# A change to a kernel

A Trainium2 kernel in Tile. Each change is traced through the code before it is run; then its result is given, and at the end why.

## The inputs

From the reference program:

~~~python
kernel_name = 'mk_gnn_preln_d1_gnn_r8_5a9f36'
_drawn_inputs = setup_inputs
def setup_inputs(seed: int=0):
    np.random.seed(seed)
    _w = jnp.asarray
    def _rec_inputs():
        import jax
        import jax.numpy as jnp
        _gk = jax.random.key(seed)
        x = -0.000202 + 1 * jax.random.normal(jax.random.fold_in(_gk, 1), (6250, 64), jnp.float32)
        src = jax.random.randint(jax.random.fold_in(_gk, 2), (200000,), 0, 6250, jnp.int32)
        dst = jax.random.randint(jax.random.fold_in(_gk, 3), (200000,), 0, 6250, jnp.int32)
        _o = jnp.argsort(dst, stable=True)
        src = src[_o]
        dst = dst[_o]
        return (x, src, dst)
    x, src, dst = _rec_inputs()
    def _L0_gnn_setup():
        import jax, jax.numpy as jnp
        import numpy as np
        N_NODES = 12500
        N_EDGES = 200000
        D = 64
        def _ngcf_conv(x, W1, W2, src, dst, n_nodes):
            ones = jnp.ones(src.shape[0], dtype=x.dtype)
            deg_out = jnp.clip(jax.ops.segment_sum(ones, src, num_segments=n_nodes), 1.0)
            deg_in = jnp.clip(jax.ops.segment_sum(ones, dst, num_segments=n_nodes), 1.0)
            norm = jax.lax.rsqrt(deg_out[src] * deg_in[dst])
            h_src = x[src]
            h_dst = x[dst]
            msg = (h_src @ W1 + h_src * h_dst @ W2) * norm[:, None]
            agg = jax.ops.segment_sum(msg, dst, num_segments=n_nodes)
            return x @ W1 + agg
        key = jax.random.key(seed)
        ks = jax.random.split(key, 8)
        s = 1.0 / np.sqrt(D)
        return {'x': jax.random.normal(ks[0], (N_NODES, D), dtype=jnp.float32), 'edge_src': jax.random.randint(ks[1], (N_EDGES,), 0, N_NODES, dtype=jnp.int32), 'edge_dst': jax.random.randint(ks[2], (N_EDGES,), 0, N_NODES, dtype=jnp.int32), 'W1_1': jax.random.normal(ks[3], (D, D), dtype=jnp.float32) * s, 'W2_1': jax.random.normal(ks[4], (D, D), dtype=jnp.float32) * s, 'W1_2': jax.random.normal(ks[5], (D, D), dtype=jnp.float32) * s, 'W2_2': jax.random.normal(ks[6], (D, D), dtype=jnp.float32) * s}
    _L0_gnn_all = _L0_gnn_setup()
    _L0_gnn_in = {k: v for k, v in _L0_gnn_all.items() if k in ('W1_1', 'W2_1', 'W1_2', 'W2_2')}
    del _L0_gnn_all
    return {'x': x, 'src': src, 'dst': dst, 'L0_gnn_W1_1': _L0_gnn_in['W1_1'], 'L0_gnn_W2_1': _L0_gnn_in['W2_1'], 'L0_gnn_W1_2': _L0_gnn_in['W1_2'], 'L0_gnn_W2_2': _L0_gnn_in['W2_2']}
def setup_inputs(seed=0):
    import zlib
    import numpy as np
    out = dict(_drawn_inputs(seed))
    spreads = {}
    factors = {}
    for name, (base, spread) in spreads.items():
        noise = np.random.default_rng([zlib.crc32(name.encode()), seed]).standard_normal(out[name].shape)
        drawn = base * np.exp(spread * noise) if base else spread * noise
        out[name] = jnp.asarray(drawn.astype(out[name].dtype))
    for name, factor in factors.items():
        out[name] = (out[name] * factor).astype(out[name].dtype)
    return out
~~~

## The kernel

This version passes the check below. Parts that the changes do not touch are left out, as marked.

~~~python
from contextlib import ExitStack
import numpy as np
import concourse.bass as bass
import concourse.tile as tile
from concourse import mybir
from concourse.bass import ds
from concourse._compat import with_exitstack
F32 = mybir.dt.float32
F16 = mybir.dt.float16
BF16 = mybir.dt.bfloat16
FP8 = mybir.dt.float8e5
FP8C = mybir.dt.float8e4
I32 = mybir.dt.int32
I16 = mybir.dt.int16
U8 = mybir.dt.uint8
AF = mybir.ActivationFunctionType
OP = mybir.AluOpType
AX = mybir.AxisListType
PSUM = bass.MemoryType.PSUM
DRAM = bass.MemoryType.DRAM
P = 128
N, D, E = 6250, 64, 200000
EPS = 1e-5
NB = -(-N // P)
NP = NB * P
NFULL, NREST = divmod(N, P)
WD = 3
CW = 10
GC = 4
GW = CW * GC
BG = 3
BW = BG * GW
BD = BW * WD
NW = -(-N // WD)
NBLK = -(-NW // BW)
NCH = -(-NW // CW)
NGRP = -(-NCH // GC)
LASTW = NCH * CW - (NBLK - 1) * BW
NPB = NBLK - 1
WIDE = [BW] * (NPB - 1) + [NW - (NPB - 1) * BW]
COLS = [w * WD for w in WIDE]
RES = (0, NPB - 3, NPB - 2, NPB - 1)
SLOT = P
EP = E + SLOT
NQ = 4
PE_ = 125
EC = E // (NQ * PE_)
E0 = PE_ * EC
TABS = ((1, 4), (2, 8), (NQ, NBLK))
TLEN = [k * E0 for k, _ in TABS[:-1]] + [EP]
NR = E // EC
HC = 7
NHC = NB // HC
GEN_ACT, CNT_ACT = 8, 3
FB = 18
LOADS = 3, 5
PAD = P - BW
XW = NBLK * BW + PAD
MAGIC = 1.5 * 2.0**23
assert NQ * PE_ * EC == E and NB % HC == 0 and COLS[-1] <= 512
NWD = -(-NB // 4)
NL, NH = CW * 32, CW * NWD
NG = NL + NH
ONE = 2.0**6
UNIT = 2.0**-9
MANY = 0x00F0F0F0
LO = 2.0**11
S1 = 2.0**12
HMAX = 28672.0
EXPO = 0x7F800000
_C32 = {}
_w = 0
for _n, _k in (("vcol", NBLK), ("frow", len(TABS)), ("sel", BG * P), ("shift", BW), ("corner", BW),
               ("utri", BW), ("ident", P), ("iota", 512), ("offs", NBLK), ("pidx", 1)):
    _C32[_n] = (_w, _w + _k)
# ... lines 76 to 79 left out
XA = 3 * BW + PAD
def _constants():
    c = np.zeros((P, _C32W), np.float32)
    def put(name):
        a, b = _C32[name]
        return c[:, a:b]
    p = np.arange(P)
    r, q = p // 32, p % 32
# ... lines 88 to 113 left out
    )
    return c, m
@with_exitstack
def tile_fast(ctx, tc, io, bad_i):
    nc = tc.nc
    x, src, dst, w1_1, w2_1, w1_2, w2_2, c32_d, c16_d, out = io
    const = ctx.enter_context(tc.tile_pool(name="const", bufs=1))
    resp = ctx.enter_context(tc.tile_pool(name="resp", bufs=1))
    dram = ctx.enter_context(tc.tile_pool(name="dram", bufs=1, space=DRAM))
    i0 = _C32["ident"][0]
    c32 = [None, const.tile([P, _C32W - i0], F32, name="c32b")]
    def cc(name, rows=P):
        a, b = _C32[name]
        return c32[0][:rows, a:b] if b <= i0 else c32[1][:rows, a - i0 : b - i0]
    ones = const.tile([P, P], F32, name="ones")
    nc.gpsimd.memset(ones, 1.0)
    warm = const.tile([P, 1], BF16, name="warm")
    ones_b = const.tile([P, 1], BF16, name="ones_b")
    nc.gpsimd.memset(ones_b, 1.0)
    w12 = [const.tile([P, D], F32, name=f"w12_{k}") for k in range(2)]
    r_in = const.tile([P, NB], F32, name="r_in")
    r_io = const.tile([P, NB], F32, name="r_io")
    r_out = const.tile([P, NB], F32, name="r_out")
    dstk = const.tile([P, NBLK], F32, name="dstk")
    ysel = const.tile([P, 1], I32, name="ysel")
    s2 = const.tile([P, 1], F32, name="s2")
    undo = const.tile([P, 1], F32, name="undo")
    part = const.tile([P, 1], F32, name="part")
    nc.gpsimd.memset(part[:D], 1.0)
    nc.gpsimd.memset(part[D:], 1.0 / LO)
    HT = resp.tile([P, NP], F32, name="HT")
    resident = {b: resp.tile([P, NB, WIDE[b]], I32, name=f"res{b}") for b in RES}
    turns = {(NPB - k) % 2: resident[NPB - k] for k in (2, 3)}
    keep = ctx.enter_context(tc.tile_pool(name="keep", bufs=1, side="right"))
    Ad = {b: dram.tile([P, NB, WIDE[b]], I32, name=f"A{b}") for b in range(NPB) if b not in RES}
    tabs = [dram.tile([3 * n, 1], I32, name=f"tab{k}") for k, n in enumerate(TLEN)]
    degd = dram.tile([NBLK * BD, 1], F32, name="degd")
    yd = [dram.tile([P * NB, P], F16, name=f"yd{k}") for k in range(2)]
    def kp(ins):
        return tc.keep_in_program_order(ins)
    def rsqrt(pool, r, v, n):
        t = pool.tile([P, n], F32, name="nt")
        nc.vector.reciprocal(t, v)
        nc.scalar.activation(r, t, AF.Sqrt)
        nc.vector.tensor_mul(t, r, r)
        nc.vector.tensor_mul(t, t, v)
        nc.vector.tensor_scalar(t, t, -0.5, 1.5, op0=OP.mult, op1=OP.add)
        nc.vector.tensor_mul(r, r, t)
    sr, sp = ExitStack(), ExitStack()
    with ExitStack() as st:
        st.enter_context(tc.manual_schedule(engines={mybir.EngineType.Pool}))
        featp = st.enter_context(tc.tile_pool(name="featp", bufs=FB))
        cp = st.enter_context(tc.tile_pool(name="cp", bufs=3))
        sm = st.enter_context(tc.tile_pool(name="sm", bufs=1))
        lp = keep
        xp = st.enter_context(tc.tile_pool(name="xp", bufs=2))
        ps_m = sp.enter_context(tc.tile_pool(name="ps_m", bufs=1, space=PSUM, side="right"))
        ps_d = sp.enter_context(tc.tile_pool(name="ps_d", bufs=1, space=PSUM, side="right"))
        ps_g = st.enter_context(tc.tile_pool(name="ps_g", bufs=3, space=PSUM))
        ps_a = st.enter_context(tc.tile_pool(name="ps_a", bufs=3, space=PSUM))
        feats = {}
        cnt_in = sm.tile([BW, 2, NBLK], F32, name="cnt_in")
        run_i = sm.tile([BW, NBLK], I32, name="run_i")
        vnext = sm.tile([BW, NBLK], F32, name="vnext")
        vhalf = sm.tile([BW, NBLK], F32, name="vhalf")
        idx = sm.tile([P, NBLK, BG], I32, name="idx")
        nrep = sm.tile([P, NBLK, BG], F32, name="nrep")
        s_n = sm.tile([BW, 2, NBLK + 1], F32, name="s_n")
        nxt = sm.tile([BW, NBLK], F32, name="nxt")
        uns = lp.tile([P, NQ + len(TABS)], F32, name="uns")
        mg = sm.tile([P, GC, NG], BF16, name="mg")
        base = sm.tile([BW, NBLK], F32, name="base")
        ridx = sm.tile([BW, NBLK], I32, name="ridx")
        acc = ps_d.tile([P, NB], F32, name="acc")
        acc_x = lp.tile([P, NB], F32, name="acc_x")
        hp_ = sr.enter_context(tc.tile_pool(name="hp_", bufs=1, side="right"))
        h = hp_.tile([P, NB, D], F32, name="h")
        at = {}
        def when(c, fn, *a):
            at.setdefault(c, []).append((fn, a))
        scr = resident[NPB - 1].rearrange("p h w -> p (h w)")
        used = {}
        def carve(t, words):
            a = used.get(id(t), 0)
            used[id(t)] = a + words
            assert a + words <= t.shape[1]
            return t[:, a : a + words].bitcast(I32)
        dst_i, src_i = (
            carve(HT, NQ * EC)[:PE_].rearrange("p (q c) -> p q c", q=NQ) for _ in range(2)
# ... lines 203 to 213 left out
        after = sm.tile([PE_, NQ], I32, name="after")
# ... lines 215 to 217 left out
        samp_i = sm.tile([PE_, NQ, 1], I32, name="samp_i")
        c32[0] = sm.tile([P, i0], F32, name="c32a")
        v1 = _C32["frow"][1]
        nc.sync.dma_start(out=samp_i, in_=dstv[:, :, EC - 1 :])
        nc.scalar.dma_start(out=v16[:, :XA], in_=c16_d[:PE_, GC * NG :])
        nc.sync.dma_start(out=dst_i[:, 0], in_=dstv[:, 0])
        nc.scalar.dma_start(out=c32[0][:, :v1], in_=c32_d[:, :v1])
        nc.sync.dma_start(out=src_i[:, 0], in_=srcv[:, 0])
        nc.sync.dma_start(out=c32[0][:, v1:_C32A], in_=c32_d[:, v1:_C32A])
        nc.sync.dma_start(
            out=mg, in_=c16_d[:, : GC * NG].rearrange("p (r k) -> p r k", r=GC).bitcast(BF16)
        )
        nc.sync.dma_start(out=c32[1], in_=c32_d[:, i0:])
        nc.sync.dma_start(out=dst_i[:, 1:], in_=dstv[:, 1:])
        nc.sync.dma_start(out=src_i[:, 1:], in_=srcv[:, 1:])
        nc.sync.dma_start(out=c32[0][:, _C32A:], in_=c32_d[:, _C32A:i0])
        PARTS = ((0, 3), (3, 8), (8, 13), (13, NBLK))
        LESS = max(b1 - b0 for b0, b1 in PARTS) * BW + PAD
        less = carve(scr, NQ * LESS // 2)[:PE_].bitcast(BF16)
        less = less.rearrange("p (q w) -> p q w", q=NQ)
        for b0, b1 in PARTS[1:]:
            nc.gpsimd.iota(
                v16[:, b0 * BW + PAD : b1 * BW + PAD],
                pattern=[[WD, (b1 - b0) * BW]],
                base=WD * (b0 * BW + PAD), channel_multiplier=0,
            )
        tails = sm.tile([3, SLOT], I32, name="tails")
        nc.gpsimd.memset(tails, 0)
        nc.gpsimd.memset(s_n[:, 0, NBLK:], float(E))
        nc.gpsimd.memset(s_n[:, 1, NBLK:], 0.0)
        nc.gpsimd.memset(uns, 0.0)
        tabv = [t.rearrange("(f e) one -> f (e one)", f=3) for t in tabs]
        nc.sync.dma_start(out=tabv[-1][:, E:], in_=tails)
        samp = sm.tile([PE_, NQ], F32, name="samp")
        cnts, cns = {}, {}
        def rows_a(b0, b1):
# ... lines 254 to 259 left out
            cnt = ps_a.tile([P, NBLK], F32, name="pa")
# ... lines 261 to 270 left out
        def rows_b(b0, b1):
            c = cnts.pop(b0)[:BW, b0:b1]
            nc.vector.tensor_scalar(ridx[:, b0:b1], c, float(NR - 1), None, op0=OP.min)
            nc.vector.tensor_scalar(
                base[:, b0:b1], c, float(NR - 1), float(EC), op0=OP.min, op1=OP.mult
            )
            nc.vector.tensor_scalar(
                base[:, b0:b1], base[:, b0:b1], EC / 2.0, None, op0=OP.add
            )
        drows = dst.rearrange("(r c) -> r c", c=EC)
        def search(b):
            row = rows[b % 3][:BW]
            nc.gpsimd.indirect_dma_start(
                out=row,
                out_offset=None,
# ... lines 286 to 288 left out
            cn = sm.tile([BW, 1], F32, name="cn", bufs=4)
# ... lines 290 to 293 left out
        def searched(b):
            nc.vector.scalar_tensor_tensor(
                s_n[:, 0, b : b + 1], cns.pop(b), 0.5, base[:, b : b + 1], op0=OP.mult, op1=OP.add
            )
        def windows(b0, b1):
            n = b1 - b0
            pn = ps_m.tile([BW, NBLK], F32, name="m")
# ... lines 301 to 310 left out
            pr = ps_m.tile([P, BG, 2, NBLK], F32, name="m")
# ... lines 312 to 320 left out
            lo = 0
            for k, (pieces, hi) in enumerate(TABS):
                u, v = max(lo, b0), min(hi, b1)
                lo = hi
# ... lines 325 to 333 left out
        def runs(b):
            row = xp.tile([BW, SLOT], I32, name="run", bufs=6)
            nc.gpsimd.indirect_dma_start(
                out=row,
                out_offset=None,
# ... lines 339 to 341 left out
            for k, v in enumerate((cc("vcol", BW), vnext)):
                hit = xp.tile([BW, SLOT], BF16, name="below")
# ... lines 344 to 347 left out
        def fields(q):
# ... lines 349 to 356 left out
            def affine(o, i, m, c):
                return nc.scalar.activation(o, i, AF.Copy, scale=m, bias=c)
            hb, ha, lb, la, pw = (wk[k] for k in ("hb", "ha", "lb", "la", "pw"))
            pin = kp if q else lambda ins: ins
            pin(affine(t0, d, 1.0 / WD, -1.0 / WD))
            pin(ts_(hb, s, 7, 3, op0=OP.arith_shift_right, op1=OP.bitwise_and))
# ... lines 363 to 377 left out
        def put(q, k):
            kp(
                nc.sync.dma_start(
                    out=tabv[k][:, q * E0 : (q + 1) * E0].rearrange("f (p c) -> p f c", p=PE_),
                    in_=fts[q % 2],
                )
            )
        def mask(b):
            for g in range(b * BG, min((b + 1) * BG, NGRP)):
                fh = feats[g].bitcast(BF16).rearrange("p (e two) -> p e two", two=2)[:, :, 0]
                nc.vector.scalar_tensor_tensor(
                    fh, cc("iota")[:, :SLOT], nrep[:, b, g % BG : g % BG + 1], fh,
                    op0=OP.is_lt, op1=OP.mult,
                )
        def gather(b):
            for g in range(b * BG, min((b + 1) * BG, NGRP)):
                feats[g] = featp.tile([P, SLOT], I32, name="feat")
                nc.gpsimd.indirect_dma_start(
                    out=feats[g],
                    out_offset=None,
                    in_=tabs[[b < hi for _, hi in TABS].index(True)],
                    in_offset=bass.IndirectOffsetOnAxis(
                        ap=idx[:, b, g % BG : g % BG + 1], axis=0
                    ),
                )
        def order():
            for q in range(NQ):
                row = hit
                nc.vector.scalar_tensor_tensor(
                    row[:, : EC - 1], dst_i[:, q, : EC - 1], 0.0, dst_i[:, q, 1:],
                    op0=OP.add, op1=OP.is_gt, accum_out=uns[:PE_, q : q + 1],
                )
            row = hit
            nc.vector.scalar_tensor_tensor(
                row[:, :NQ], dst_i[:, :, EC - 1], 0.0, after,
                op0=OP.add, op1=OP.is_gt, accum_out=uns[:PE_, NQ : NQ + 1],
            )
        def far():
            lo = 0
            for k, (_, hi) in enumerate(TABS[:-1]):
                nc.vector.tensor_scalar(
                    hit[:BW, lo:hi], s_n[:, 0, lo:hi], float(TLEN[k] - SLOT), None,
                    op0=OP.is_gt, op1=OP.add, accum_out=uns[:BW, NQ + 1 + k : NQ + 2 + k],
                )
                lo = hi
        def load_rest():
            rows_ec = dst.rearrange("(r c) -> r c", c=EC)
            for q in range(NQ):
                n = PE_ if q < NQ - 1 else PE_ - 1
                r0 = q * PE_ + 1
                nc.scalar.dma_start(out=after[:n, q : q + 1], in_=rows_ec[r0 : r0 + n, :1])
            nc.scalar.dma_start(
                out=after[PE_ - 1 :, NQ - 1 : NQ], in_=dst[E - 1 :].rearrange("(r c) -> r c", c=1)
            )
            for k, (a, b) in enumerate(((w1_1, w2_1), (w1_2, w2_2))):
                nc.scalar.dma_start(out=w12[k][:D], in_=a)
                nc.scalar.dma_start(out=w12[k][D:], in_=b)
        def all_fields(q):
            for _ in fields(q):
                pass
        def rows_below(b0, b1):
            rows_a(b0, b1)
            rows_b(b0, b1)
        nc.gpsimd.tensor_scalar(vhalf, cc("vcol", BW), -0.5, None, op0=OP.add)
        nc.gpsimd.tensor_scalar(vnext, cc("vcol", BW), 1.0, None, op0=OP.add)
        with tc.manual_schedule(
            engines={mybir.EngineType.DVE, mybir.EngineType.Activation}
# ... lines 445 to 464 left out
        for b in range(3, NBLK):
            for k, fn in enumerate((search, searched)):
                when(max(0, 6 * (b - 5)) + k, fn, b)
        for c, b0, b1 in ((2, 2, 5), (28, 5, 9), (60, 9, 13), (100, 13, NBLK)):
# ... lines 469 to 473 left out
        for b in range(2, NBLK):
            last = min(BG * b + BG - 1, NGRP - 1)
            c = (0, 0, 3, 14)[b] if b < 4 else max(12 * b - 20, GC * (last - FB + 1) + 4)
            when(c, gather, b)
            when(GC * BG * b - 6, mask, b)
# ... lines 479 to 481 left out
        when(104, far)
        when(76, order)
        mean = lp.tile([P, NB], F32, name="mean")
        var = lp.tile([P, NB], F32, name="var")
        rstd = lp.tile([P, NB], F32, name="rstd")
        oh_lo = lp.tile([P, P], BF16, name="oh_lo")
        oh_hi = lp.tile([P, NB], BF16, name="oh_hi")
        od_lo = lp.tile([P, P], F32, name="od_lo")
        od_hi = lp.tile([P, NB], F32, name="od_hi")
        total = lp.tile([P, 1], F32, name="total")
        root = lp.tile([P, NB], F32, name="root")
        def scales():
            wa = xp.tile([P, D], F32, name="wa")
# ... lines 495 to 497 left out
            pb = ps_m.tile([P, D], F32, name="m")
            nc.tensor.matmul(pb, ones, wa, start=True, stop=True)
            t = lp.tile([P, 1], F32, name="top")
# ... lines 501 to 507 left out
            nc.vector.tensor_scalar(undo, t, 2.0**-14 / UNIT, None, op0=OP.mult)
        def over_d(v, k, n=HC):
            return v[:, k * HC : k * HC + n].unsqueeze(2).to_broadcast([P, n, D])
        xall = HT.rearrange("p (t b d) -> p t b d", t=2, d=D)
        def load_x(k):
            full = min(HC, NFULL - k * HC)
            if full < HC:
                nc.gpsimd.memset(xall[:, 0, NFULL, :], 0.0)
                kp(nc.sync.dma_start(out=xall[:NREST, 0, NFULL, :], in_=x[NFULL * P :]))
            kp(
                nc.sync.dma_start(
                    out=xall[:, 0, k * HC : k * HC + full, :],
                    in_=x[k * HC * P : (k * HC + full) * P].rearrange("(b p) d -> p b d", p=P),
                )
            )
        def ln_a(k):
            s = slice(k * HC, (k + 1) * HC)
            xt = xall[:, 0, s, :]
            nc.vector.tensor_reduce(mean[:, s], xt, AX.X, OP.add)
            nc.vector.tensor_scalar(mean[:, s], mean[:, s], 1.0 / D, None, op0=OP.mult)
            nc.gpsimd.tensor_tensor(h[:, s, :], xt, over_d(mean, k), op=OP.subtract)
            sq = xall[:, 1, s, :]
            nc.scalar.activation(sq, h[:, s, :], AF.Square)
            nc.vector.tensor_reduce(var[:, s], sq, AX.X, OP.add)
        def ln_b():
            nc.vector.tensor_scalar(var, var, 1.0 / D, EPS, op0=OP.mult, op1=OP.add)
            rsqrt(lp, rstd, var, NB)
        def ln_c(k):
            s = slice(k * HC, (k + 1) * HC)
            nc.gpsimd.tensor_scalar(h[:, s, :], h[:, s, :], 0.0, None, op0=OP.max)
            nc.gpsimd.tensor_tensor(h[:, s, :], h[:, s, :], over_d(rstd, k), op=OP.mult)
        def excess_a():
            ex = lp.tile([BW, NBLK], F32, name="ex")
# ... lines 541 to 543 left out
            pe = ps_m.tile([P, 2, NBLK], F32, name="m")
            nc.tensor.matmul(pe[:BW, 0, :], cc("utri", BW), ex, start=True, stop=True)
            nc.tensor.matmul(pe[:, 1, :], ones[:BW], ex, start=True, stop=True)
            a = lp.tile([P, NBLK], F32, name="scan_a")
            b = lp.tile([P, NBLK], F32, name="scan_b")
# ... lines 549 to 556 left out
            upto = lp.tile([BW, NBLK], F32, name="upto")
            nc.vector.tensor_tensor(upto, pe[:BW, 0, :], a[:BW], op=OP.add)
            nc.vector.tensor_tensor(upto, upto, pe[:BW, 1, :], op=OP.subtract)
            val = lp.tile([BW, NBLK + 1], F32, name="val")
            nc.vector.memset(val[:, NBLK:], 0.0)
            nc.vector.tensor_tensor(val[:, :NBLK], nxt, upto, op=OP.subtract)
            pv = ps_m.tile([BW, NBLK], F32, name="m")
            nc.tensor.matmul(pv, cc("shift", BW), val[:, :NBLK], start=True, stop=False)
            nc.tensor.matmul(pv, cc("corner", BW), val[:, 1:], start=False, stop=True)
            step = lp.tile([BW, NBLK], F32, name="step")
            nc.vector.tensor_tensor(step, pv, val[:, :NBLK], op=OP.subtract)
            return upto, val, step
        def excess_m(b):
            box["m", b] = m = xp.tile([BW, P], F32, name="past", bufs=5)
            nc.vector.tensor_scalar(
                m, cc("iota", BW)[:, :P], box["ex"][0][:, b : b + 1], None, op0=OP.is_ge
            )
        def excess_b(b):
            upto, val, step = box["ex"]
            if b == 0:
                box["pk"] = ps_m.tile([P, 1], F32, name="m")
                nc.tensor.matmul(box["pk"], ones[:1], val[:1, :1], start=True, stop=False)
            nc.tensor.matmul(
                box["pk"], box.pop(("m", b)), step[:, b : b + 1],
                start=False, stop=(b == NBLK - 1),
            )
        def excess_c():
            ev = lp.tile([P, 2], F32, name="ev")
            nc.vector.tensor_copy(ev[:, :1], box["pk"])
            nc.vector.tensor_tensor(ev[:, 1:], cc("pidx"), total, op=OP.is_lt)
            e_f = lp.tile([P, 1], F32, name="e_f")
            nc.vector.tensor_tensor(e_f, ev[:, :1], cc("pidx"), op=OP.add)
            nc.vector.tensor_tensor(e_f, e_f, ev[:, 1:], op=OP.mult)
            e_i = lp.tile([P, 1], I32, name="e_i")
# ... lines 591 to 593 left out
            both = lp.tile([P, 2], I32, name="both")
            for k, a in enumerate((src, dst)):
                nc.gpsimd.indirect_dma_start(
                    out=both[:, k : k + 1],
                    out_offset=None,
# ... lines 599 to 601 left out
            lohi = lp.tile([P, 2, 2], I32, name="lohi")
            nc.vector.tensor_scalar(lohi[:, :, 0], both, 7, None, op0=OP.arith_shift_right)
            nc.vector.tensor_scalar(lohi[:, :, 1], both, P - 1, None, op0=OP.bitwise_and)
            lf = lp.tile([P, 2, 2], F32, name="lf")
# ... lines 606 to 614 left out
            px = ps_m.tile([P, NB], F32, name="m")
# ... lines 616 to 621 left out
            d1 = lp.tile([P, 1], F32, name="d1")
# ... lines 623 to 625 left out
        def deg_in_a():
            d3 = lp.tile([BW, NBLK, WD], F32, name="d3")
            off = lp.tile([BW, NBLK], F32, name="off")
# ... lines 629 to 636 left out
            )
            nc.sync.dma_start(
                out=degd.rearrange("(b w j) one -> w b (j one)", w=BW, j=WD), in_=d3
            )
        def deg_in_b():
            dn = lp.tile([NB, P], F32, name="dn")
            nc.sync.dma_start(out=dn, in_=degd[:NP].rearrange("(b p) one -> b (p one)", p=P))
            pd = ps_m.tile([P, NB], F32, name="m")
            nc.tensor.matmul(pd, dn, cc("ident", NB)[:, :NB], start=True, stop=False)
            nc.tensor.matmul(pd, od_lo, od_hi, start=False, stop=True)
            v = lp.tile([P, NB], F32, name="deg")
            nc.vector.tensor_scalar(v, pd, 1.0, None, op0=OP.max)
            rsqrt(lp, r_in, v, NB)
            nc.vector.tensor_mul(root, v, r_in)
        box = {}
        for k in range(NHC):
            when(84 + 2 * k, load_x, k)
            when(108 + 5 * k, ln_a, k)
        when(146, ln_b)
        for k in range(NHC):
            when(150 + 4 * k, ln_c, k)
        when(80, scales)
# ... lines 659 to 665 left out
        def gen(c):
            g, r = divmod(c, GC)
            f2 = feats[g].bitcast(BF16).rearrange("p (e two) -> p e two", two=2)
            pg = ps_g.tile([P, NG], F32, name="pg")
            nc.tensor.matmul(pg[:, :NL], f2[:, :, 1], mg[:, r, :NL], start=True, stop=True)
            nc.tensor.matmul(pg[:, NL:], f2[:, :, 0], mg[:, r, NL:], start=True, stop=True)
            gt = cp.tile([P, NG], I32, name="gt")
            if c % 8 < GEN_ACT:
                nc.scalar.activation(gt, pg, AF.Relu)
            else:
                nc.vector.tensor_scalar(gt, pg, 0.0, None, op0=OP.max)
            g8 = gt.bitcast(FP8)
            return (
                g8[:, : 4 * NL].rearrange("p (w k) -> p w k", w=CW),
                g8[:, 4 * NL :].rearrange("p (w k) -> p w k", w=CW)[:, :, :NB],
            )
        def store(b, k, blk):
            s = slice(k * HC, (k + 1) * HC)
            kp(nc.sync.dma_start(out=Ad[b][:, s, :], in_=blk[:, s, :]))
        AHEAD = 2
        made = {}
        blk = None
        for c in range(-AHEAD, NCH):
            if c + AHEAD < NCH:
                made[c + AHEAD] = gen(c + AHEAD)
            if c < 0:
                continue
            for fn, a in at.pop(c, ()):
                fn(*a)
            lt, jt = made.pop(c)
            b, cb = divmod(c, BW // CW)
            if cb == 0:
                pb = min(b, NPB - 1)
                w0 = (b - pb) * BW
                blk = resident.get(pb)
                if blk is None:
                    blk = turns[b % 2]
                if b == NBLK - 1:
                    assert BW + LASTW >= WIDE[-1]
            pa = ps_a.tile([P, CW, NB], F32, name="pa")
            for w in range(CW):
                l, m = lt[:, w], jt[:, w]
                nc.tensor.matmul(pa[:, w, :], l, m, start=True, stop=True)
                nc.tensor.matmul(
                    acc, l, m, start=(c == 0 and w == 0), stop=(c == NCH - 1 and w == CW - 1)
                )
            nw = min(CW, WIDE[pb] - w0 - cb * CW)
            to = blk[:, :, w0 + cb * CW : w0 + cb * CW + nw].rearrange("p h w -> p w h")
            if c % 8 < (CNT_ACT if c > 8 else 1):
                nc.scalar.activation(to, pa[:, :nw], AF.Copy, scale=ONE)
            else:
                nc.vector.tensor_scalar(to, pa[:, :nw], ONE, None, op0=OP.mult)
            if pb in Ad and cb == BW // CW - 1:
                for k in range(NHC):
                    when(c + 1 + k, store, b, k, blk)
        assert not at
    def pool(name, bufs, space=bass.MemoryType.SB, side="left"):
        return ctx.enter_context(
            tc.tile_pool(name=name, bufs=bufs, space=space, side=side, reuse_waits="tile")
        )
    yp = pool("yp", 1)
    ys = [yp.tile([P, NB, P], F16, name=f"y{k}") for k in "AB"]
# ... lines 728 to 730 left out
    ps_p = pool("ps_p", 3, PSUM)
    ps_w = pool("ps_w", 2, PSUM)
    seen = yp.tile([P, HC * BW], I32, name="seen")
    deg = lp.tile([P, NB], F32, name="do_f")
    nc.vector.scalar_tensor_tensor(deg, acc, ONE, acc_x, op0=OP.mult, op1=OP.add)
    sp.close()
    ps_t = pool("ps_t", 2, PSUM, side="right")
    d_i = lp.tile([P, NB], I32, name="do_i")
    nc.vector.tensor_scalar(d_i, deg, 2.0**25, None, op0=OP.min)
    dout = lp.tile([P, NB], F32, name="dout")
    nc.vector.tensor_reduce(
        dout, d_i.bitcast(U8).rearrange("p (b k) -> p b k", k=4)[:, :, :WD], AX.X, OP.add
    )
    degv = lp.tile([P, NB], F32, name="deg")
    nc.vector.tensor_scalar(degv, dout, 1.0, None, op0=OP.max)
    rsqrt(lp, r_out, degv, NB)
    r_sc = lp.tile([P, NB], F32, name="r_sc")
    nc.vector.tensor_scalar(r_sc, r_out, S1, None, op0=OP.mult)
    def split(to, y, n):
        nc.scalar.copy(to[:, :, :D], y)
        rest = zp.tile([P, HC, D], F32, name="rest")[:, :n]
        nc.vector.tensor_tensor(rest, y, to[:, :, :D], op=OP.subtract)
        nc.scalar.activation(to[:, :, D:], rest, AF.Copy, scale=LO)
    def put_y(layer, s):
        nc.gpsimd.dma_start(
            out=yd[layer].rearrange("(p b) d -> p b d", p=P)[:, s, :], in_=ys[layer][:, s, :]
        )
    def first_y(k):
        s = slice(k * HC, (k + 1) * HC)
        y = hp_.tile([P, HC, D], F32, name="y", bufs=2)
        (nc.vector if k == 0 else nc.gpsimd).tensor_tensor(
            y, h[:, s, :], over_d(r_sc, k), op=OP.mult
        )
        split(ys[0][:, s, :], y, HC)
        put_y(0, s)
    def other_scales():
        nc.vector.tensor_mul(r_io, r_in, r_out)
        nc.vector.tensor_scalar(r_io, r_io, s2, None, op0=OP.mult)
    def turn(b0):
        n = min(4, NB - b0)
        hp = zp.tile([P, 4, P], F32, name="h2")
        nc.vector.tensor_tensor(
            hp[:, :n, :D],
            h[:, b0 : b0 + n, :],
            root[:, b0 : b0 + n].unsqueeze(2).to_broadcast([P, n, D]),
            op=OP.mult,
        )
        nc.scalar.copy(hp[:, :n, D:], h[:, b0 : b0 + n, :])
        pt = ps_t.tile([P, 4 * P], F32, name="pt")
        for i in range(n):
            nc.tensor.transpose(pt[:, i * P : (i + 1) * P], hp[:, i, :], cc("ident"))
        nc.scalar.copy(HT[:, b0 * P : (b0 + n) * P], pt[:, : n * P])
    def all_placed():
        chk = lp.tile([P, 4], F32, name="chk")
# ... lines 785 to 791 left out
        pc = ps_w.tile([P, 4, D], F32, name="pw")[:, 0, :4]
        nc.tensor.matmul(pc, ones, chk, start=True, stop=True)
        bd = lp.tile([P, 5], F32, name="bd")
# ... lines 795 to 798 left out
        bs = lp.tile([P, 1], F32, name="bs")
# ... lines 800 to 802 left out
    def gather_y(layer):
        yx[layer] = exq.tile([P, P], F16, name="yx")
        nc.gpsimd.indirect_dma_start(
            out=yx[layer],
            out_offset=None,
            in_=yd[layer],
            in_offset=bass.IndirectOffsetOnAxis(ap=ysel[:, :1], axis=0),
        )
    acc_p = {}
    def counts(layer, b, h0, h1, i):
        if b in resident:
            return resident[b][:, h0:h1, :]
        k = 0 if len(loads) == 1 else int(i % sum(LOADS) >= LOADS[0])
        a = loads[k].tile([P, HC, BW], I32, name="ld")[:, : h1 - h0, :]
        nc.sync.dma_start(out=a, in_=Ad[b][:, h0:h1, :])
        return a
    def look(a):
        n, w = a.shape[1], a.shape[2]
        v = seen[:, : n * w].rearrange("p (h w) -> p h w", w=w)
        nc.vector.tensor_tensor(v, v, a, op=OP.bitwise_or)
    def products(layer, b, h0, h1, a):
        if h0 == 0:
            acc_p[layer, b] = ps_p.tile([P, 512], F32, name="pp")
        a8 = a.bitcast(FP8C).rearrange("p h (w j) -> p h w j", j=4)
        o = acc_p[layer, b][:, : COLS[b]].rearrange("p (w j) -> p w j", j=WD)
        for hi in range(h0, h1):
            nc.tensor.matmul(
                o, ys[layer][:, hi, :], a8[:, hi - h0, :, :WD], start=(hi == 0), stop=False
            )
    def extra(layer, b):
        n = COLS[b]
        xe = exq.tile([P, COLS[-1]], F16, name="xe")
        nc.vector.tensor_scalar(
            xe[:, :n], cc("iota")[:, :n], dstk[:, b : b + 1], UNIT,
            op0=OP.is_equal, op1=OP.mult,
        )
        nc.tensor.matmul(acc_p[layer, b][:, :n], yx[layer], xe[:, :n], start=False, stop=True)
    def combine_z(layer, b):
        n = COLS[b]
        pp = acc_p.pop((layer, b))
        sw = zp.tile([P, COLS[-1]], F32, name="sw")
        nc.scalar.activation(sw[:D, :n], pp[D:, :n], AF.Copy, scale=1.0 / LO)
# ... lines 845 to 848 left out
        z = HT[:, b * BD : b * BD + n]
        for s, op in ((slice(0, D), OP.add), (slice(D, P), OP.mult)):
            nc.vector.scalar_tensor_tensor(
                z[s], sw[s, :n], undo[s] if layer else 1.0 / (S1 * UNIT), z[s],
                op0=OP.mult, op1=op,
            )
    left = {l: {c: set() for c in range(NB)} for l in range(2)}
    for l in range(2):
        for b in range(NPB):
            for c in range(b * BD // P, -(-(b * BD + COLS[b]) // P)):
                left[l][c].add(b)
    def chunks(layer, b):
        cs = []
        for c, bs in left[layer].items():
            if b in bs:
                bs.discard(b)
                if not bs:
                    cs.append(c)
        assert cs == list(range(cs[0], cs[-1] + 1)) and len(cs) <= 4
        return cs
    def over(v, c, n):
        return v[:, c : c + n].unsqueeze(2).to_broadcast([P, n, D])
    pend = {}
    def combine_w(layer, b):
        cs = chunks(layer, b)
        c0, n = cs[0], len(cs)
        pw = ps_w.tile([P, 4, D], F32, name="pw")
        for i, c in enumerate(cs):
            nc.tensor.matmul(
                pw[:, i, :], HT[:, c * P : (c + 1) * P], w12[layer], start=True, stop=True
            )
        if layer == 1:
            xo = zp.tile([P, 4, D], F32, name="xo")
            o = zp.tile([P, 4, D], F32, name="o")
            full = min(n, NFULL - c0)
            for t, a, ld in ((xo, x, True), (o, out, False)):
                if not ld:
                    nc.vector.tensor_tensor(o[:, :n], pw[:, :n], over(r_in, c0, n), op=OP.mult)
                    nc.vector.tensor_tensor(o[:, :n], o[:, :n], xo[:, :n], op=OP.add)
                dv = a[c0 * P : (c0 + full) * P].rearrange("(b p) d -> p b d", p=P)
                if ld:
                    if full < n:
                        nc.vector.memset(xo[:, full, :], 0.0)
                        nc.gpsimd.dma_start(out=xo[:NREST, full, :], in_=a[NFULL * P :])
                    nc.gpsimd.dma_start(out=xo[:, :full], in_=dv)
                else:
                    if full < n:
                        nc.sync.dma_start(out=a[NFULL * P :], in_=o[:NREST, full, :])
                    (nc.gpsimd if full == n else nc.sync).dma_start(out=dv, in_=o[:, :full])
            return
        h2 = zp.tile([P, 4, P], F32, name="h2")
        nc.scalar.activation(h2[:, :n, :D], pw[:, :n], AF.Relu)
        nc.vector.tensor_tensor(h2[:, :n, D:], h2[:, :n, :D], over(r_in, c0, n), op=OP.mult)
        y = zp.tile([P, 4, D], F32, name="o")
        nc.vector.tensor_tensor(y[:, :n], h2[:, :n, :D], over(r_io, c0, n), op=OP.mult)
        s = slice(c0, c0 + n)
        split(ys[1][:, s, :], y[:, :n], n)
        put_y(1, s)
        pend[b] = h2, cs
    def combine_t(b):
        h2, cs = pend.pop(b)
        c0, n = cs[0], len(cs)
        pt = ps_t.tile([P, 4 * P], F32, name="pt")
        for i in range(n):
            nc.tensor.transpose(pt[:, i * P : (i + 1) * P], h2[:, i, :], cc("ident"))
        nc.scalar.copy(HT[:, c0 * P : (c0 + n) * P], pt[:, : n * P])
    seq, last = [], {}
    order = [NPB - 1] + list(range(NPB - 1))
    for l in range(2):
        for b in order:
            n = HC if COLS[b] == BD else HC * BD // COLS[b]
            seq += [(l, b, h, min(h + n, NB)) for h in range(0, NB, n)]
            last[l, b] = len(seq) - 1
    todo = {}
    def later(i, fn, *a):
        todo.setdefault(i, []).append((fn, a))
    later(NHC, other_scales)
    later(NHC, gather_y, 0)
    for (l, b), i in last.items():
        lag = (2, 4)[l] if b == order[0] else 0
        later(i + lag, extra, l, b)
        later(i + max(lag + 1, 2), combine_z, l, b)
        later(i + max(lag + 2, 3), combine_w, l, b)
        if l == 0:
            later(i + max(lag + 2, 3) + 1, combine_t, b)
            if b == order[-1]:
                later(i + 4, gather_y, 1)
                later(i + 8, all_placed)
    c = order[0] * BD // P // 4 * 4
    firsts = list(range(c, NB, 4)) + list(range(0, c, 4))
    for k, c in enumerate(firsts):
        later(NHC + 1 + 2 * k, turn, c)
    def more_loads():
        sr.close()
        loads.append(pool("loadq", LOADS[1], side="right"))
    later(NHC + 1 + 2 * len(firsts), more_loads)
    nc.gpsimd.memset(seen, 0)
    for i in range(len(seq) + 8):
        if i < NHC:
            first_y(i)
        if i < len(seq):
            a = counts(*seq[i], i)
            products(*seq[i], a)
            if seq[i][0] == 0:
                look(a)
        for fn, a in todo.pop(i, ()):
            fn(*a)
    assert not todo
@with_exitstack
def tile_any(ctx, tc, io):
    nc = tc.nc
    x, src, dst, w1_1, w2_1, w1_2, w2_2, c32_d, c16_d, out = io
    TN = 512
    NT = -(-NP // TN)
    NC = E // PE_
    sb = ctx.enter_context(tc.tile_pool(name="any_sb", bufs=1))
    wk = ctx.enter_context(tc.tile_pool(name="any_wk", bufs=2))
    ps = ctx.enter_context(tc.tile_pool(name="any_ps", bufs=2, space=PSUM))
    dram = ctx.enter_context(tc.tile_pool(name="any_dram", bufs=1, space=DRAM))
    iota = sb.tile([P, TN], F32, name="iota")
    ident = sb.tile([P, P], F32, name="ident")
    for t, k in ((iota, "iota"), (ident, "ident")):
        nc.sync.dma_start(out=t, in_=c32_d[:, _C32[k][0] : _C32[k][1]])
    ws = []
    for k, w in enumerate((w1_1, w2_1, w1_2, w2_2)):
        t = sb.tile([D, D], F32, name=f"w{k}")
        nc.sync.dma_start(out=t, in_=w)
        ws.append(t)
    src_i = sb.tile([PE_, NC], I32, name="src_i")
    dst_i = sb.tile([PE_, NC], I32, name="dst_i")
    nc.sync.dma_start(out=src_i, in_=src.rearrange("(p c) -> p c", p=PE_))
    nc.sync.dma_start(out=dst_i, in_=dst.rearrange("(p c) -> p c", p=PE_))
    dst_f = sb.tile([PE_, NC], F32, name="dst_f")
    nc.vector.tensor_copy(dst_f, dst_i)
    x_sb = sb.tile([P, NB, D], F32, name="x_sb")
    nc.vector.memset(x_sb[:, NFULL, :], 0.0)
    nc.sync.dma_start(
        out=x_sb[:, :NFULL, :], in_=x[: NFULL * P].rearrange("(b p) d -> p b d", p=P)
    )
    nc.sync.dma_start(out=x_sb[:NREST, NFULL, :], in_=x[NFULL * P :])
    def rsqrt(r, v):
        t = wk.tile([P, NB], F32, name="nt")
        nc.vector.reciprocal(t, v)
        nc.scalar.activation(r, t, AF.Sqrt)
        nc.vector.tensor_mul(t, r, r)
        nc.vector.tensor_mul(t, t, v)
        nc.vector.tensor_scalar(t, t, -0.5, 1.5, op0=OP.mult, op1=OP.add)
        nc.vector.tensor_mul(r, r, t)
    deg = {}
    for k in ("src", "dst"):
        deg[k] = sb.tile([P, NB], F32, name=f"deg_{k}")
        nc.vector.memset(deg[k], 0.0)
    with tc.For_i(0, NC, 1) as c:
        for k, t in (("src", src_i), ("dst", dst_i)):
            col = wk.tile([PE_, 1], I32, name="col")
            nc.vector.tensor_copy(col, t[:, ds(c, 1)])
            dig = wk.tile([PE_, 2], I32, name="dig")
            nc.vector.tensor_scalar(dig[:, :1], col, P - 1, None, op0=OP.bitwise_and)
            nc.vector.tensor_scalar(dig[:, 1:], col, 7, None, op0=OP.arith_shift_right)
            dgf = wk.tile([PE_, 2], F32, name="dgf")
            nc.vector.tensor_copy(dgf, dig)
            lo = wk.tile([PE_, P], BF16, name="lo")
            hi = wk.tile([PE_, NB], BF16, name="hi")
            nc.vector.tensor_scalar(lo, iota[:PE_, :P], dgf[:, :1], None, op0=OP.is_equal)
            nc.vector.tensor_scalar(hi, iota[:PE_, :NB], dgf[:, 1:], None, op0=OP.is_equal)
            pd = ps.tile([P, NB], F32, name="pd")
# ... lines 1015 to 1017 left out
    for k in ("src", "dst"):
        r[k] = sb.tile([P, NB], F32, name=f"r_{k}")
        nc.vector.tensor_scalar(deg[k], deg[k], 1.0, None, op0=OP.max)
        rsqrt(r[k], deg[k])
    def over(v, b=0, n=NB):
        return v[:, b : b + n].unsqueeze(2).to_broadcast([P, n, D])
    h = sb.tile([P, NB, D], F32, name="h")
    y = sb.tile([P, NB, D], F32, name="y")
    mean = wk.tile([P, NB], F32, name="mean")
    var = wk.tile([P, NB], F32, name="var")
    rstd = wk.tile([P, NB], F32, name="rstd")
    nc.vector.tensor_reduce(mean, x_sb, AX.X, OP.add)
    nc.vector.tensor_scalar(mean, mean, 1.0 / D, None, op0=OP.mult)
    nc.vector.tensor_tensor(h, x_sb, over(mean), op=OP.subtract)
    nc.vector.tensor_mul(y, h, h)
    nc.vector.tensor_reduce(var, y, AX.X, OP.add)
    nc.vector.tensor_scalar(var, var, 1.0 / D, EPS, op0=OP.mult, op1=OP.add)
    rsqrt(rstd, var)
    nc.vector.tensor_scalar(h, h, 0.0, None, op0=OP.max)
    nc.vector.tensor_tensor(h, h, over(rstd), op=OP.mult)
    T = sb.tile([D, NT * TN], F32, name="T")
    table = dram.tile([NP, D], F32, name="table")
    for layer in range(2):
        nc.vector.tensor_tensor(y, h, over(r["src"]), op=OP.mult)
        nc.sync.dma_start(out=table.rearrange("(b p) d -> p b d", p=P), in_=y)
        nc.vector.memset(T, 0.0)
        with tc.For_i(0, NC, 1) as c:
            col = wk.tile([PE_, 1], I32, name="col")
            nc.vector.tensor_copy(col, src_i[:, ds(c, 1)])
            dcl = wk.tile([PE_, 1], F32, name="dcl")
            nc.vector.tensor_copy(dcl, dst_f[:, ds(c, 1)])
            rows = wk.tile([PE_, D], F32, name="rows")
            nc.gpsimd.indirect_dma_start(
                out=rows, out_offset=None, in_=table,
                in_offset=bass.IndirectOffsetOnAxis(ap=col[:, :1], axis=0),
            )
            for k in range(NT):
                oh = wk.tile([PE_, TN], F32, name="oh")
                nc.vector.tensor_scalar(oh, iota[:PE_], dcl, None, op0=OP.is_equal)
                nc.vector.tensor_scalar(dcl, dcl, -float(TN), None, op0=OP.add)
                pw = ps.tile([D, TN], F32, name="pw")
# ... lines 1059 to 1061 left out
        for b in range(NB):
            c = slice(b * P, (b + 1) * P)
            pt = ps.tile([D, P], F32, name="pd")
            nc.tensor.transpose(pt, h[:, b, :], ident)
            ht = wk.tile([D, P], F32, name="ht")
            nc.vector.tensor_copy(ht, pt)
            hw = wk.tile([D, P], F32, name="hw")
            nc.vector.tensor_mul(hw, T[:, c], ht)
            p1 = ps.tile([P, D], F32, name="p1")
            p2 = ps.tile([P, D], F32, name="pw")
            nc.tensor.matmul(p1, ht, ws[2 * layer], start=True, stop=True)
            nc.tensor.matmul(p2, T[:, c], ws[2 * layer], start=True, stop=False)
            nc.tensor.matmul(p2, hw, ws[2 * layer + 1], start=False, stop=True)
            t = wk.tile([P, D], F32, name="t")
            nc.vector.tensor_tensor(
                t, p2, r["dst"][:, b : b + 1].to_broadcast([P, D]), op=OP.mult
            )
            nc.vector.tensor_tensor(t, t, p1, op=OP.add)
            if layer == 0:
                nc.scalar.activation(h[:, b, :], t, AF.Relu)
                continue
            nc.vector.tensor_tensor(t, t, x_sb[:, b, :], op=OP.add)
            n = P if b < NFULL else NREST
            nc.sync.dma_start(out=out[b * P : b * P + n], in_=t[:n])
@with_exitstack
def kernel_body(ctx, tc, *io):
    nc = tc.nc
    flag = ctx.enter_context(tc.tile_pool(name="flag", bufs=1))
    bad_i = flag.tile([1, 1], I32, name="bad_i")
    tile_fast(tc, io, bad_i)
    bad = nc.values_load(
        bad_i, min_val=0, max_val=1 << 24,
        skip_runtime_bounds_check_because="a count of edges and nodes",
    )
    with tc.If(bad > 0):
        tile_any(tc, io)
_INS = ["x", "src", "dst", "L0_gnn_W1_1", "L0_gnn_W2_1", "L0_gnn_W1_2", "L0_gnn_W2_2"]
_OUTS = [((N, D), "float32")]
def kernel(**inputs):
# ... lines 1101 to 1105 left out
    host = [(n, np.ascontiguousarray(inputs[n])) for n in _INS]
    host += list(zip(("c32", "c16"), _constants()))
    for name, a in host:
        arrays[f"in_{name}_dram"] = a
        args.append(nc.dram_tensor(f"in_{name}_dram", a.shape, mybir.dt.from_np(a.dtype), kind="ExternalInput").ap())
    for i, (shape, dtype) in enumerate(_OUTS):
        dt = mybir.dt.from_np(np.dtype(dtype))
        args.append(nc.dram_tensor(f"out_{i}_dram", shape, dt, kind="ExternalOutput").ap())
    with _tile.TileContext(nc, schedule_with_timeline_sim=True) as tc:
        kernel_body(tc, *args)
    r = _run(nc, [arrays], core_ids=[0])
    return r.results[0]["out_0_dram"]
~~~

## The check

Each version is built for the chip and then run in the instruction-level simulator with its race detector on. The run must end, and the outputs must be finite and agree with the reference within bounds. A version can fail by a data race, a semaphore race, a deadlock, NaN or inf, wrong values, a read of memory that it has not written, or a refusal by the build. The simulator fills memory that was never written with NaN and refuses most reads of bytes that still belong to an earlier tile. Tile gives a tile its slot at its first write; tiles of one tag take their slots in the order in which the code first writes them, while other ready work may be reordered; a deadlock over slots is found when the kernel is built.

## Change 1, to the kernel above

~~~diff
--- before.py
+++ after.py
@@ -746,23 +746,22 @@
     rsqrt(lp, r_out, degv, NB)
     r_sc = lp.tile([P, NB], F32, name="r_sc")
     nc.vector.tensor_scalar(r_sc, r_out, S1, None, op0=OP.mult)
+    def over(v, c, n):
+        return v[:, c : c + n].unsqueeze(2).to_broadcast([P, n, D])
     def split(to, y, n):
         nc.scalar.copy(to[:, :, :D], y)
         rest = zp.tile([P, HC, D], F32, name="rest")[:, :n]
         nc.vector.tensor_tensor(rest, y, to[:, :, :D], op=OP.subtract)
         nc.scalar.activation(to[:, :, D:], rest, AF.Copy, scale=LO)
-    def put_y(layer, s):
-        nc.gpsimd.dma_start(
+    def put_y(layer, s=slice(0, NB)):
+        nc.sync.dma_start(
             out=yd[layer].rearrange("(p b) d -> p b d", p=P)[:, s, :], in_=ys[layer][:, s, :]
         )
-    def first_y(k):
-        s = slice(k * HC, (k + 1) * HC)
-        y = hp_.tile([P, HC, D], F32, name="y", bufs=2)
-        (nc.vector if k == 0 else nc.gpsimd).tensor_tensor(
-            y, h[:, s, :], over_d(r_sc, k), op=OP.mult
-        )
-        split(ys[0][:, s, :], y, HC)
-        put_y(0, s)
+    def first_y(b0, n):
+        s = slice(b0, b0 + n)
+        y = hp_.tile([P, HC, D], F32, name="y", bufs=2)[:, :n]
+        (nc.gpsimd if b0 else nc.vector).tensor_tensor(y, h[:, s, :], over(r_sc, b0, n), op=OP.mult)
+        split(ys[0][:, s, :], y, n)
     def other_scales():
         nc.vector.tensor_mul(r_io, r_in, r_out)
         nc.vector.tensor_scalar(r_io, r_io, s2, None, op0=OP.mult)
@@ -866,8 +865,6 @@
                     cs.append(c)
         assert cs == list(range(cs[0], cs[-1] + 1)) and len(cs) <= 4
         return cs
-    def over(v, c, n):
-        return v[:, c : c + n].unsqueeze(2).to_broadcast([P, n, D])
     pend = {}
     def combine_w(layer, b):
         cs = chunks(layer, b)
@@ -913,7 +910,14 @@
             nc.tensor.transpose(pt[:, i * P : (i + 1) * P], h2[:, i, :], cc("ident"))
         nc.scalar.copy(HT[:, c0 * P : (c0 + n) * P], pt[:, : n * P])
     seq, last = [], {}
-    order = [NPB - 1] + list(range(NPB - 1))
+    order = [NPB - 1]
+    held = [b for b in RES if b != NPB - 1]
+    rest = [b for b in range(NPB) if b not in RES]
+    for k, b in enumerate(rest):
+        order.append(b)
+        if k % 3 == 2 and held:
+            order.append(held.pop(0))
+    assert not held
     for l in range(2):
         for b in order:
             n = HC if COLS[b] == BD else HC * BD // COLS[b]
@@ -923,9 +927,13 @@
     def later(i, fn, *a):
         todo.setdefault(i, []).append((fn, a))
     later(NHC, other_scales)
-    later(NHC, gather_y, 0)
+    later(NHC, put_y, 0)
+    later(NHC + 1, gather_y, 0)
+    n_look = len(order) // 2
+    looks = {(0, b) for b in order[1:n_look] if b not in RES}
+    looks |= {(1, b) for b in order if (0, b) not in looks}
     for (l, b), i in last.items():
-        lag = (2, 4)[l] if b == order[0] else 0
+        lag = (3, 4)[l] if b == order[0] else 0
         later(i + lag, extra, l, b)
         later(i + max(lag + 1, 2), combine_z, l, b)
         later(i + max(lag + 2, 3), combine_w, l, b)
@@ -933,7 +941,6 @@
             later(i + max(lag + 2, 3) + 1, combine_t, b)
             if b == order[-1]:
                 later(i + 4, gather_y, 1)
-                later(i + 8, all_placed)
     c = order[0] * BD // P // 4 * 4
     firsts = list(range(c, NB, 4)) + list(range(0, c, 4))
     for k, c in enumerate(firsts):
@@ -942,14 +949,17 @@
         sr.close()
         loads.append(pool("loadq", LOADS[1], side="right"))
     later(NHC + 1 + 2 * len(firsts), more_loads)
+    later(last[1, order[-2]] + 2, all_placed)
+    end = len(seq) + 4
     nc.gpsimd.memset(seen, 0)
+    firsts_y = [(0, 2), (2, 5)] + [(k, HC) for k in range(HC, NB, HC)]
     for i in range(len(seq) + 8):
-        if i < NHC:
-            first_y(i)
+        if i < len(firsts_y):
+            first_y(*firsts_y[i])
         if i < len(seq):
             a = counts(*seq[i], i)
             products(*seq[i], a)
-            if seq[i][0] == 0:
+            if seq[i][:2] in looks:
                 look(a)
         for fn, a in todo.pop(i, ()):
             fn(*a)
~~~

### Trace

1. Diff, hunk by hunk.
 - `over` moves above `split`; its body is unchanged.
 - `put_y` moves from the Pool queue to `nc.sync.dma_start` and gains a default slice 0:NB. It touches `ys[layer]` and `yd[layer]`.
 - `first_y(k)` becomes `first_y(b0, n)`: it writes `ys[0][:, b0:b0+n, :]` and no longer stores to DRAM. Tags `y` and `rest` keep their shapes.
 - `order` interleaves the resident blocks; it touches `seq`, `last` and `chunks`.
 - `put_y(0)` is queued at NHC, `gather_y(0)` at NHC+1, and the lag of block 16 in layer 0 goes from 2 to 3.
 - `looks` selects which count tiles are ORed into `seen`; `all_placed` moves to layer 1.
 - `firsts_y` replaces seven equal pieces by (0,2), (2,5), (7,7), ..., (42,7), one per trip.

2. Constants. N=6250 gives NB=49, NFULL=48, NW=2084, NBLK=18, NPB=17. COLS is 360 for blocks 0 to 15 and (2084-1920)*3=492 for block 16. RES=(0,14,15,16), HC=NHC=7.

3. Does the new order break the assertions of `chunks`? `rest` is 1..13 and `held` is [0,14,15]. After k=2, 5 and 8 one is popped, giving 16,1,2,3,0,4,5,6,14,7,8,9,15,10,11,12,13, with `held` empty. Block 16 covers columns 5760..6251, chunks 45-48. Block 1 (360..719) completes 3,4, since 2 waits for block 0 and 5 waits for block 2. Block 2 completes 5-7, block 3 8-10, block 0 0-2, block 4 11-13, block 5 14-15, block 6 16-18. Block 14 completes 40,41, because 39 waits for 13 and 42 for 15. Blocks 7, 8 and 9 complete 19-21, 22-24 and 25-27. Block 15 completes 42-44, block 10 28-29, 11 30-32, 12 33-35, and 13 36-39. Every list is non-empty, contiguous and at most four long, so `assert cs == list(range(...)) and len(cs) <= 4` holds.

4. Is HT filled by `turn` before `combine_z`? Block 16 has n=7*360//492=5, hence ten pieces and last=9. With lag 3, `extra` is at 12, `combine_z` at 13, `combine_w` at 14 and `combine_t` at 15. `turn(44)` is at 8 and `turn(48)` at 10, both earlier. Block 1 has last=16 and z at 18, with turns for chunks 0 and 4 at 12 and 14. Block 14 has last=65, with turns for 36 and 40 at 30 and 32. This closes.

5. PSUM tag `pp` has 3 bufs. Block 16 is live over trips 0..13, block 1 over 10..18, block 2 over 17..25: two live at once. In layer 1 block 16 is live over 122..136 and block 1 starts at 132, while block 13 of layer 0 ends at 123. No slot cycle is seen.

6. Does the gather of `yd[0]` follow the whole store? Trip 7 runs `first_y(42, 7)` first, then `put_y(0)` from `later(NHC, put_y, 0)`; `gather_y(0)` is at trip 8 and `extra(0,16)` at 12. The source and destination are both F16, so there is no cast, and the Trainium skill's DMA page ties only cast, accumulate and the like to GpSimd. The sync queue is legal. The cross-queue order on `yd[0]` comes from tracked accesses, the store being written first in the code.

7. Layer 1: `combine_w(0,13)` is at 121+3=124 and `gather_y(1)` at 125. The pieces of `products(1,16)` read ys[1] 5k..5k+4 at trip 122+k; chunks 36-39, written at 124, are first read at trip 129. Closed.

8. Does each `products(0,16)` piece find its ys[0] columns written? The loop is `first_y(*firsts_y[i])`, then `a = counts(*seq[i], i)`, then `products(*seq[i], a)`. The first ten entries of seq are (0,16,0,5), (0,16,5,10), (0,16,10,15), and so on.
 - Trip 0: `first_y(0, 2)` runs `split(ys[0][:, 0:2, :], y, 2)`. Then `for hi in range(h0, h1)` issues matmuls on `ys[0][:, hi, :]` for hi=0..4. Columns 2, 3 and 4 have no writer yet.
 - Trip 1: `first_y(2, 5)` writes 2..6; matmuls read 5..9. Columns 7, 8 and 9 are unwritten.
 - Trip 2: `first_y(7, 7)` writes 7..13; matmuls read 10..14. Column 14 is unwritten.
 - Trip 3: 14..20 written, 15..19 read: fine. The last piece, trip 9, reads 45..48 after trip 7 wrote 42..48.
 In the version before, trip 0 wrote 0..6 and read 0..4, trip 1 wrote up to 13 and read 5..9, trip 2 wrote up to 20 and read 10..14.

9. Could dependency tracking rescue this? Dependencies follow the order of accesses in the code. A matmul traced before the `split` that writes its columns gets no wait on that write; the later write waits for the read instead. Delaying the matmul until after trip 1 would contradict that edge.

10. Could another write cover these bytes? `ys` comes from `yp.tile([P, NB, P], F16, ...)`. The printed writers of ys[0] are only `split` from `first_y`. The few lines left out after its allocation are not guessed at; no printed memset covers it. `yp` opens on the left side after `st` has closed, so its space is likely that of pools such as `featp` and `sm`: columns 2..4 would hold an earlier tile's bytes, or NaN where nothing ever wrote. Either way the matmul of hi=2 reads bytes that ys[0] does not own as data.

11. `looks`: order[1:8] minus RES is 1..6 in layer 0, and the other blocks are looked at in layer 1. `all_placed` is at last[1,12]+2 = 236+2 = 238, while block 13's pieces run over 237..243, so the pieces of 239..243 are ORed after the check. That weakens the guard only; its body is left out in part. The unused `end` is harmless.

12. Weighing. The order, the chunks, the PSUM slots and the DRAM handoff close. The late look is a gap in a guard, not a failure by itself. The fault that is certain on every schedule is trip 0: the matmuls for hi=2,3,4 of block 16 read ys[0] columns that are written only in trip 1, with the same fault at 7-9 and 14. It is met at the very start of the product phase, before any value could reach an output. The forecast is a refused read of unwritten or stale bytes; NaN in the sums is the next nearest outcome, if the bytes were never used.

Verdict before the run: it reads memory that it has not written, or goes out of bounds (chance of passing: 3 in 100).

### Result

The version read memory that it had not written, or went out of bounds.

~~~text
RuntimeError: Attempt to read data for sbuf tensor yA_6921 (id: 427) accessed memory that's potentially conflicting with
  - feat_5115 (line 394, id: 333)
~~~

## Trying a fix

Steps 8 and 10 found this: `yA_6921` (id 427) is `ys[0]`, and `feat_5115` (line 394, id 333) is the earlier tile on its unwritten columns. The repair must write columns before their matmuls. Step 11's early `all_placed` has the same ordering slip and moves too.

~~~diff
--- before.py
+++ after.py
@@ -950,11 +950,11 @@
         loads.append(pool("loadq", LOADS[1], side="right"))
     later(NHC + 1 + 2 * len(firsts), more_loads)
-    later(last[1, order[-2]] + 2, all_placed)
+    later(last[1, order[-1]], all_placed)
     end = len(seq) + 4
     nc.gpsimd.memset(seen, 0)
     firsts_y = [(0, 2), (2, 5)] + [(k, HC) for k in range(HC, NB, HC)]
     for i in range(len(seq) + 8):
-        if i < len(firsts_y):
-            first_y(*firsts_y[i])
+        for piece in firsts_y[:2] if i == 0 else firsts_y[i + 1 : i + 2]:
+            first_y(*piece)
         if i < len(seq):
             a = counts(*seq[i], i)
~~~

Trip 0 writes columns 0 to 6 and reads 0 to 4; trip i then writes up to 7i+6, ahead of 5i+4, and trip 6 ends at 48, before the store at trip 7. Two `y` tiles fit its two slots. `all_placed` at trip 243 follows the last `look`. The remaining risks are the bulk store on the sync queue, the new block order and left-out lines, which the early failure kept from being exercised. Chance of passing: 87 in 100.

The patched version passed the check.

The run confirms that both hunks together pass; the patched version was not run on a chip. The second hunk cures the fault and keeps the small piece of two columns, as well as the new block order. The first gives up only the earlier place of `all_placed`, which now follows trip 243's `look`. No run tested that hunk alone, so it is not proven, and what `all_placed` does with `seen` is partly left out.

## Why change 1 failed

The rule that decides the case: the simulator refuses most reads of bytes that still belong to an earlier tile, and dependencies follow the order of accesses in the code, so a tile's bytes must be written, in code order, before the matmul that reads them. Before the change the seven-column pieces protected these lines, since trips 0 to 6 each wrote up to column 7i+6 before reading up to 5i+4, and all 49 columns were written before trips 7 to 9 read theirs. A chip would be harmed (not run): the matmul waits for no write that comes later in the code, and that write waits for the matmul's read, so leftover bytes enter block 16's sums as F16 values.

The trace in hindsight. The forecast was right. Step 8 decided it by running the first trips with both column ranges; step 9 showed that no dependency could delay the matmul. Step 10 rested on a guess, "its space is likely that of pools such as `featp` and `sm`", and on unseen lines after the allocation of `ys`; the message settles the owner and rules out a covering write to the bytes read. Step 11's observation on `all_placed` recounts correctly. The patched version moves that call behind the last `look`, so its pass does not show whether the check would have noticed the gap.

To carry over. When a producer loop is cut into uneven pieces while its consumer keeps its own piece size in the same trips, tabulate written and read ranges for each early trip: every range must be written, in code order, before the instruction that reads it.
